# A change to a kernel

A Trainium2 kernel in raw Bass. Each change is traced through the code before it is run; then its result is given, and at the end why.

## The inputs

From the reference program:

~~~python
kernel_name = 'mk_decoder_postln_d1_seqx_r4_9c2466'
~~~

The reference program's inputs, by name, type and shape:

~~~text
x: float32 [4, 512, 512]
ctx_1024: float32 [4, 512, 256]
L0_attn_Wq: float32 [512, 512]
L0_attn_bq: float32 [512]
L0_attn_Wk: float32 [512, 512]
L0_attn_bk: float32 [512]
L0_attn_Wv: float32 [512, 512]
L0_attn_bv: float32 [512]
L0_attn_Wo: float32 [512, 512]
L0_attn_bo: float32 [512]
L0_xattn_Wq: float32 [128, 256]
L0_xattn_bq: float32 [128]
L0_xattn_Wk: float32 [128, 256]
L0_xattn_bk: float32 [128]
L0_ffn_w_gate: float32 [2048, 512]
L0_ffn_w_up: float32 [2048, 512]
L0_ffn_w_down: float32 [512, 2048]
~~~

## The kernel

This version passes the check below. Parts that the changes do not touch are left out, as marked.

~~~python
from contextlib import ExitStack
import numpy as np
import concourse.bass as bass
from concourse import mybir
F32 = mybir.dt.float32
F32R = mybir.dt.float32r
ALU = mybir.AluOpType
ACT = mybir.ActivationFunctionType
AX = mybir.AxisListType
P = 128
B, S, E = 4, 512, 512
H, D = 16, 32
CTX, DK = 256, 128
HID = 2048
ST = S // P
KT = E // P
CT = CTX // P
G = H // 4
TILES = 16
SLOTS = G * TILES
PROBS = 4
HT = HID // P
EPS = 1e-5
# ... lines 24 to 42 stand in the diff
         (("t", 3), 250, (4,), 2), (("a", 3), 252, (4,), 1)]
CHAINS = ("m0:0 c2:3 c3:4 m1:1 AV r15:0 t4:5 t5:6 m2:7 e4:3 e5:4 m3:0 e6:1 e7:2 c4:5 c5:6 t6:7 t7:3 a4:4 a5:0 o12:1 a6:2 a7:5 o13:6 "
          "e8:7 e9:3 o14:4 e10:0 e11:1 m4:2 o15:5 t8:6 t9:7 a8:3 a9:4 m5:0 u0:1 u1:2 c6:5 c7:6 a10:7 a11:3 t10:4 t11:0 m6:1 "
          "u2:2 u3:5 e12:6 e13:7 m7:3 e14:4 e15:0 m8:1 u4:2 u5:5 t12:6 t13:7 t14:3 t15:4 u6:0 a12:1 a13:2 m9:5 u7:6 u8:7 "
          "a14:3 a15:4 m10:0 u9:1 u10:2 u11:5 m11:6 u12:7 u13:2 m12:3 m13:4 m14:0 m15:1")
LENGTHS = {"c": 6, "e": 3, "t": 2, "a": 2, "u": 2, "r": 2, "m": 12, "o": 12}
FIRST_PAIR = ([("X2", n) for n in range(ST)] + [("T", 0), ("T", 1), ("B22", 0), ("T", 2), ("T", 3), ("B22", 1)] +
              [("T", n) for n in range(4, 2 * ST)])
HOPS = {"c": ((1, 2, 3), (1, 4, 8)), "t": ((1, 2), (1, 4)), "a": ((1, 2), (1, 4)), "u": ((1, 2), (1, 4)),
        "e": ((1, 2, 3), (1, 5, 10)), "m": ((1, 2, 3), (1, 9, 15)), "o": ((1, 2, 3, 5), (1, 1, 9, 15)), "r": ((1,), (1,))}
OPERANDS = {"A11": 0, "A12": 1, "A22": 2, "S1": 3, "S2": 4, "S3": 5, "S4": 6}
PRODUCTS = {"p1": ("A11", "B11"), "p2": ("A12", "B21"), "p3": ("S4", "B22"), "p4": ("A22", "T4"),
            "p5": ("S1", "T1"), "p6": ("S2", "T2"), "p7": ("S3", "T3")}
ORDER = ("p1", "p6", "p7", "p2", "p5", "p4", "p3")
SECOND_PAIR = [(name, half) for name in ("B11", "T2", "T3", "B21", "T1", "T4", "B22") for half in range(2)]
TURN = HT - 1
ROOTS = {h: (2 * ST + 2 * (h - 2), 2 * ST + 2 * (h - 2) + 1) for h in range(2, 2 + ST)}
NORMS = {h + 1: tiles for h, tiles in ROOTS.items()}
# ... lines 61 to 69 left out
def pj_bank(key, start):
    return {"q": 0, "k": 1, "r": 1, "b": 1}.get(key[0], start % TILES // 12)
def in_bank(n):
    return 0 < n
def units():
    out = []
    for n in range(GROUPS):
        out.append((("q", n), TILES * n - 29, (3, 3, 3, 3)))
        out.append((("k", n), TILES * n - 24, (4, 4, 4)))
        out.append((("r", n), TILES * n + RECIPS, (4,)))
    out.append((("b", 0), 15, (1, 1, 1, 1)))
    for b in range(B):
        for s in range(ST):
            if b or s < 2:
                out.append((("v", ST * b + s), TILES * G * b - 21 + (0, 4, 16, 20)[s], (3, 3, 3, 3)))
            out.append((("o", ST * b + s), TILES * G * b + (75, 79, 91, 95)[s], (3, 3, 3, 3)))
# ... lines 86 to 112 left out
def turned(n, u, k):
    late = (6 if k < SPLIT_QK else 4) if (n, u) == (1, 1) else 0
    return ENDS["qk"[u], n] + k + late
# ... lines 116 to 120 left out
def program(nc, ctx, d, out):
    def sb(name, shape, dt=F32, on=ctx):
        return on.enter_context(nc.sbuf_tensor(name, shape, dt))
    def sem(name):
        return ctx.enter_context(nc.semaphore(name))
    ident, mhalf, pbias = sb("ident", [P, P]), sb("mhalf", [P, 1]), sb("pbias", [P, 2])
    emax, nemax, esum, erec = (sb(n, [P, KT]) for n in ("emax", "nemax", "esum", "erec"))
    stats2, mv2, veps2, rstd2 = ([sb(f"{n}2", [P, 2 * ST, w])] for n, w in (("stats", 6), ("mv", 2), ("veps", 1), ("rstd", 1)))
    with ExitStack() as first:
        wv_hi, wv_lo = (sb(n, [P, KT, E], F32R, first) for n in ("wv_hi", "wv_lo"))
        x_raw = sb("x_raw", [P, 2, S], F32, first)
        w_hi, w_lo = (sb(n, [P, G, 2, KT, P], F32R, first) for n in ("w_hi", "w_lo"))
        xT_hi, xT_lo = (sb(n, [P, KT, S], F32R, first) for n in ("xT_hi", "xT_lo"))
        vg0 = sb("vg0", [P, ST, E], F32, first)
        cos, sin = sb("cos", [P, S], F32, first), sb("sin", [P, S], F32, first)
        raw, swp = sb("raw", [P, 2, S], F32, first), sb("swp", [P, S], F32, first)
        qk_hi = sb("qk_hi", [P, 2, S], F32R, first)
        ks0, qs0 = sb("ks0", [P, 4, S], F32R, first), sb("qs0", [P, 4, S], F32R, first)
        qs1, ks1 = sb("qs1", [P, 4, S], F32R, first), sb("ks1", [P, 4, S], F32R, first)
        prob, pT = sb("prob", [P, PROBS, S], F32, first), sb("pT", [P, 4, 10 * P], F32, first)
# ... lines 141 to 143 left out
        oT_hi, oT_lo = sb("oT_hi", [P, G, S], F32R, first), sb("oT_lo", [P, G, S], F32R, first)
        o, rb = sb("heads", [P, S], F32, first), sb("rb", [P, ST, 4, D], F32, first)
        mask, bo = sb("mask", [P, S], F32, first), sb("bo", [P, E], F32, first)
        nmax, rsum, rrec = sb("nmax", [P, 2, TILES], F32, first), sb("rsum", [P, 2, ST, 4], F32, first), sb("rrec", [P, TILES], F32, first)
        bcol = sb("bcol", [P, 3 * G], F32, first)
        stats, mv = sb("stats", [P, ST, 6], F32, first), sb("mv", [P, ST, 2], F32, first)
        rstd, veps, nmr = (sb(n, [P, ST], F32, first) for n in ("rstd", "veps", "nmr"))
    vg, qs, ks = [vg0, vg1], [qs0, qs1], [ks0, ks1]
    def cross_set(on, m):
        raw = sb(f"c_raw{m}", [P, CT, S], F32, on)
        with ExitStack() as early:
            hi, lo = sb(f"c_hi{m}", [P, CT, S], F32R, early), sb(f"c_lo{m}", [P, CT, S], F32R, early)
        e = sb(f"e{m}", [P, KT, S], F32, on)
        qk = [sb(f"{n}{m}", [P, 2, S], F32R, on) for n in ("cqk_hi", "cqk_lo")]
        x1T, att = ([sb(f"{n}_{part}{m}", [P, KT, S], F32R, on) for part in ("hi", "lo")] for n in ("x1T", "att"))
        return raw, (hi, lo), e, qk, x1T, att
# ... lines 160 to 165 left out
    t3_next, p1 = sb("t3_next", [P, ST, 2 * P]), sb("p1", [P, S])
    u2, u3, th, half, gated, gated_b = (sb(n, [P, S]) for n in ("u2", "u3", "th", "half", "gated", "gated_b"))
# ... lines 168 to 172 left out
    gates = [[sb(f"g_hi{n}", [P, 4, S], F32R), sb(f"g_lo{n}", [P, 4, S], F32R)] for n in range(2)]
    xb.append(sb("xb3", [P, ST, E]))
    x2T, x3T, t12T, t34T = ([sb(f"{n}_{m}", [P, k, S], F32R) for m in ("hi", "lo")]
# ... lines 176 to 181 left out
    wop_hi, wop_lo = [wop_hi0, wop_hi1], [wop_lo0, wop_lo1]
    wanted = {"B11": (x2T, 0), "B21": (x2T, 2), "B22": (x3T, 0), "T1": (t12T, 0), "T2": (t12T, 2), "T3": (t34T, 0), "T4": (t34T, 2)}
    fresh = {"B11": (xb[2], 0), "B21": (xb[2], 2), "B22": (xb[3], 2), "T1": (tsum[0], 0), "T2": (tsum[1], 0),
             "T3": (t3_next, 0), "T4": (tsum[1], 0)}
    flat = pT[:].rearrange("p h n -> p (h n)")
    stage = {0: flat[:, 0:2 * KT * P], 1: flat[:, 6 * KT * P:8 * KT * P], 2: flat[:, 8 * KT * P:10 * KT * P],
             3: res[:].rearrange("p s e -> p (s e)")[:, 0:2 * KT * P], "v": flat[:, 2 * KT * P:6 * KT * P],
             "o": vg1[:].rearrange("p s e -> p (s e)")}
    pj = ctx.enter_context(nc.psum_tensor("pj", [P, 2, S], F32))
    with ExitStack() as first:
        ps = first.enter_context(nc.psum_tensor("ps", [P, 2, S], F32))
        pa, pb, pc, pv = (first.enter_context(nc.psum_tensor(n, [P, S], F32)) for n in ("pa", "pb", "pc", "pv"))
    pg, pu = ctx.enter_context(nc.psum_tensor("pg", [P, S], F32)), ctx.enter_context(nc.psum_tensor("pu", [P, S], F32))
# ... lines 195 to 201 stand in the diff
    w0_in = [sem(f"w0_in{u}") for u in range(2)]
    w_in = {n: sem(f"w_in_{n}") for n in (1, 2, 3, "v", "o")}
    w_hi_done = {n: sem(f"w_hi_done_{n}") for n in (0, 1, 2, 3, "v", "o")}
    w_lo_done = {n: sem(f"w_lo_done_{n}") for n in (0, 1, 2, 3, "v", "o")}
    x0_in = [sem(f"x0_in{k}") for k in range(KT)]
    x_in = [sem(f"x_in{n}") for n in range(2)]
    xhi_done, xlo_done = sem("xhi_done"), sem("xlo_done")
    pj_full = [sem(f"pj_full{n}") for n in range(8)]
# ... lines 210 to 218 stand in the diff
    rec_done, rb_done, av_done, o_done = (sem(f"{n}_done") for n in ("rec", "rb", "av", "o"))
    r_done = sem("r_done")
    ohi_done, olo_done = sem("ohi_done"), sem("olo_done")
    res_in, res_done = sem("res_in"), sem("res_done")
    z_done, stats_done, mv_done, veps_done, rstd_done, x1_done = (
        sem(f"{n}_done") for n in ("z", "stats", "mv", "veps", "rstd", "x1"))
    x1_stored, nmr_done, spread_done, bo_done = (sem(n) for n in ("x1_stored", "nmr_done", "spread_done", "bo_done"))
    mhalf_done = sem("mhalf_done")
    p_in, p_hi_done, p_lo_done = sem("p_in"), sem("p_hi_done"), sem("p_lo_done")
    c_in, x1_in = [sem(f"c_in{n}") for n in range(2)], [sem(f"x1_in{b}") for b in range(B)]
    chi_done, clo_done = sem("chi_done"), sem("clo_done")
    cqk_moved, cqkhi_done, cqklo_done = (sem(f"cqk{n}") for n in ("_moved", "hi_done", "lo_done"))
    emax_done, nemax_done, e_done, erec_done, att_done = (
        sem(n) for n in ("emax_done", "nemax_done", "e_done", "erec_done", "att_done"))
# ... lines 233 to 250 left out
    def pair_bank(h, name):
        return six[(len(ORDER) * h + ORDER.index(name)) % 6]
    def pair_gated(h, b):
        return [g[:, 2 * (h % 2) + b, :] for g in gates[h // 2 % 2]]
    def pair_down(h):
        return [w[:, h % 2, :] for w in downs[h // 2 % 2]]
    def made(h, name):
        return len(ORDER) * h + ORDER.index(name) + 1
    def twice(h, b):
        return 2 * h + b + 1
    def buffers_free(eng, h):
        if h >= 4:
            eng.wait_ge(part_full, 2 * ST * (h // 2 - 1))
# ... lines 264 to 269 stand in the diff
    def first_pair(n):
        what, s = FIRST_PAIR[n]
        if what == "X2":
            return [v[:, :, s * P:(s + 1) * P] for v in x2T], KT
        if what == "B22":
            return [v[:, :, 2 * s * P:2 * (s + 1) * P] for v in x3T], 2
        return [v[:, :, s // 2 * P:(s // 2 + 1) * P] for v in (t12T, t34T)[s % 2]], KT
    def second_pair(n):
        name, side = SECOND_PAIR[n]
        held, k = wanted[name]
        return [v[:, k:k + 2, 2 * side * P:2 * (side + 1) * P] for v in held]
    def emptied(eng, key):
        kind, n = key
        if kind in "qk" and in_bank(n):
            eng.wait_ge(sin_done, 2 * n + "qk".index(kind) + 1)
            return
        done = {"q": raw_done[0], "k": raw_done[1], "v": v_done, "b": bo_done, "r": r_done, "o": z_done,
                "c": cqk_moved, "e": e_done, "t": t1lo_done, "a": alo_done, "m": z2_done[0], "u": t2lo_done}[kind]
        eng.wait_ge(done, n + 1)
    def o_slot(n):
        return TILES * n + (SPLIT_O if n % G or n < G else SPLIT_O + 10)
    block = ctx.enter_context(nc.Block())
    @block.sync
    def _(sp):
        def load_w(n):
            src = {"v": d["w_v"], "o": d["wo"]}[n] if n in ("v", "o") else d["w_qk"][n * P:(n + 1) * P, :]
            sp.dma_start(stage[n], src).then_inc(w_in[n], 16)
        def load_x(n):
# ... lines 298 to 328 stand in the diff
                sp.wait_ge(xlo_done, B * KT)
                sp.dma_start(p_raw[:], d["w_ctx"]).then_inc(p_in, 16)
# ... lines 331 to 337 stand in the diff
        def features(b):
            sp.wait_ge(x1_stored, 16 * (b + 1))
            if b == 0:
                full(sp, ("k", GROUPS - 1))
            elif b == 1:
# ... lines 343 to 349 stand in the diff
        def weights(h):
            if h == 0:
                full(sp, ("c", 2 * B - 1))
            elif h == 1:
                full(sp, ("a", 3 * KT - 1))
                sp.wait_ge(cqklo_done, 2 * (B - 1))
            else:
                sp.wait_ge(woplo_done, 4 * (h - 1))
                sp.wait_ge(dnlo_done, h - 1)
            j = h % HT
            sp.dma_start(f_raw[h % NR][:], d["w_ffn"][j * P:(j + 1) * P, :]).then_inc(raw_in[h % NR], 16)
# ... lines 361 to 378 stand in the diff
                sp.dma_start(prob[:, k, :], d["xT"][k * P:(k + 1) * P, :]).then_inc(x0_in[k], 16)
        load_w("v")
# ... lines 381 to 403 stand in the diff
                load_x(KT * (b + 1) + LOAD_X.index(at))
            if t >= 0 and b < B and at == 45:
                if b:
                    sp.wait_ge(x1_stored, 16 * b)
                else:
                    sp.wait_ge(w_lo_done[3], 1)
                sp.dma_start(res[:], d["x"][b * P:(b + 1) * P, :]).then_inc(res_in, 16)
            for n in range(B):
                if t == LOAD_X1[n]:
                    features(n)
                if t == LOAD_CONTEXT[n]:
                    context(n)
            for h in range(4):
# ... lines 417 to 441 left out
    def _(pe):
        def products(key):
            kind, n = key
            if kind in "qk":
                u = "qk".index(kind)
                return [(w[:, n % G, u, k, :], x[:, k, :]) for k in range(KT)
# ... lines 448 to 470 left out
            if kind in "ta":
                of = xb[n // ST] if kind == "t" else e_of[n // ST % 2]
                return [(of[:, n % ST, k * P:(k + 1) * P], ident[:]) for k in range(KT)]
            if kind == "u":
                what, s = FIRST_PAIR[n]
                if what == "X2":
                    return [(xb[0][:, s, k * P:(k + 1) * P], ident[:]) for k in range(KT)]
                if what == "B22":
                    return [(xb[1][:, r, k * P:(k + 1) * P], ident[:]) for k in (2, 3) for r in (2 * s, 2 * s + 1)]
                sums = tsum[s // 2 % 2][:].rearrange("p o m -> p (o m)")
                return [(sums[:, (4 * (s % 2) + k) * P:(4 * (s % 2) + k + 1) * P], ident[:]) for k in range(4)]
            return [(rb[:, s, :, :].rearrange("p r d -> p (r d)"), ident[:]) for s in range(ST)]
        def inputs(key, i):
            kind, n = key
            if kind in "qkv":
                of = n // G if kind in "qk" else n // ST
                if i % 3 == 0:
                    pe.wait_ge(xhi_done, KT * of + i // 3 + 1)
                if i % 3 == 2:
                    pe.wait_ge(xlo_done, KT * of + i // 3 + 1)
            if kind in "qk" and i < 2 and n < G:
                pe.wait_ge((w_hi_done, w_lo_done)[i][n], 1 if n else "qk".index(kind) + 1)
            if kind == "v" and i % 3 < 2 and n == 0:
                pe.wait_ge((w_hi_done, w_lo_done)[i % 3]["v"], i // 3 + 1)
            if kind == "o" and i % 3 == 0:
                pe.wait_ge(w_hi_done["o"], i // 3 + 1)
                pe.wait_ge(w_lo_done["o"], i // 3 + 1)
                pe.wait_ge(ohi_done, G * (n // ST) + i // 3 + 1)
# ... lines 499 to 505 stand in the diff
                    pe.wait_ge(w_in["o"], 16)
                if kind == "c":
                    pe.wait_ge(p_lo_done, 1)
                    pe.wait_ge(clo_done, n // 2 + 1)
                if kind == "e":
                    pe.wait_ge(cqkhi_done, 2 * (n // KT) + 2)
                    pe.wait_ge(cqklo_done, 2 * (n // KT) + 2)
                if kind == "t":
                    pe.wait_ge(x1_in[n // ST], 16)
                if kind == "a":
                    pe.wait_ge(att_done, n + 1)
                if kind == "m":
# ... lines 518 to 527 left out
        def unit(key, first, count):
            at, index = PLACE[key]
            pairs = products(key)
            for i in range(first, first + count):
                if i == 0 and index:
                    emptied(pe, BANKS[at][index - 1])
                if i == 0 and at == 2:
                    pe.wait_ge(o_done, min((STARTS[key] - AV) // TILES + 1, GROUPS))
                if i == 0 and at in (3, 4) and index == 0:
                    pe.wait_ge(max_done, SCORES)
                if i == 0 and at in (5, 6, 7) and index == 0:
                    pe.wait_ge((a_moved, b_moved, c_moved)[at - 5], GROUPS * ST)
                inputs(key, i)
                if key[0] in "rtau":
                    mm = pe.transpose(over[at][:, i * P:(i + 1) * P], *pairs[i])
                else:
                    mm = pe.matmul(over[at], *pairs[i], start=i == 0, stop=i == len(pairs) - 1)
            if first + count == len(pairs):
                mm.then_inc(pj_full[at], 1)
# ... lines 547 to 556 stand in the diff
            w = max(2, s + 1) * P
            pe.matmul(ps[:, t % 2, 0:w], qs[n % 2][:, r, s * P:(s + 1) * P], ks[n % 2][:, r, 0:w],
                      start=True, stop=True).then_inc(s_done, 1)
# ... lines 560 to 566 stand in the diff
            for k in range(s + 1):
                dst = (pb, pc, pb, pa)[s]
                c = (k if s else 3) * P
                mm = pe.transpose(dst[:, c:c + P], prob[:, t % PROBS, k * P:(k + 1) * P], ident[:])
            mm.then_inc(t_done, 1)
        def weighted(n):
            for moved in (a_moved, b_moved, c_moved):
                pe.wait_ge(moved, 4 * n + 4)
            pe.wait_ge(v_done, ST * (n // G) + ST)
            if n:
                pe.wait_ge(o_done, n)
            for key in BANKS[2]:
                if 0 < TILES * n + AV - STARTS[key] < TILES:
                    emptied(pe, key)
            for k, s, count, at in WEIGHTED:
                for r in range(4):
                    c = n % G * P + D * r
                    mm = pe.matmul(pv[D * r:D * r + D, s * P:(s + count) * P], vg[n // G % 2][:, k, c:c + D],
                                   pT[:, r, at * P:(at + count) * P], start=(k == 0), stop=(k == s + count - 1),
                                   tile_position=(0, D * r))
            mm.then_inc(av_done, 1)
        def three(dst, n, stationary, moving, first=True, final=True):
            for part, (a, c) in enumerate(((0, 0), (1, 0), (0, 1))):
                for k in range(n):
                    mm = pe.matmul(dst, stationary(k)[a], moving(k)[c], start=(first and part == 0 and k == 0),
                                   stop=(final and part == 2 and k == n - 1))
            return mm
        for t in range(BEGIN, END):
# ... lines 595 to 601 left out
            for n in range(GROUPS):
                if t == (TILES * n + AV if n < GROUPS - 1 else LAST_AV):
# ... lines 604 to 653 left out
        def renewed(n):
# ... lines 655 to 665 left out
            for j in range(4):
                mm = pe.transpose(pd[:, 2 + n % 2, j * P:(j + 1) * P], blocks[j], ident[:])
            mm.then_inc(t2_full, 1)
        def part(c, b, s, dst, first=True, final=True):
            cols = slice(s * P, (s + 1) * P)
            return three(dst, 2, lambda j: [g[:, cols] for g in pair_gated(2 * c + j, b)],
# ... lines 672 to 722 left out
    def _(act):
# ... lines 724 to 729 left out
        def split_x(n):
            k = n % KT
            if n < KT:
                act.wait_ge(x0_in[k], 16)
                act.copy(xT_hi[:, k, :], prob[:, k, :]).then_inc(xhi_done, 1)
            else:
                if k == 0:
                    full(act, ("k", n - 1))
                act.wait_ge(x_in[n % 2], 16 * ((n - KT) // 2 + 1))
                act.copy(xT_hi[:, k, :], x_raw[:, n % 2, :]).then_inc(xhi_done, 1)
        def project(key):
            kind, n = key
            src = over[PLACE[key][0]]
            full(act, key)
            if kind == "v":
# ... lines 745 to 754 stand in the diff
                act.activation(raw[:, u, :], src, ACT.Identity, bias=bcol[:, c:c + 1]).then_inc(raw_done[u], 1)
        def split_qk(n, u):
            act.wait_ge(rot_done, 2 * n + u + 1)
            act.copy(qk_hi[:, u, :], raw[:, u, :]).then_inc(qkhi_done, 1)
        def exp(t):
            n, i, s = t // TILES, t % TILES, ROW[t % ST]
            w = (s + 1) * P
            act.wait_ge(max_done, t + 1)
            act.activation(prob[:, t % PROBS, 0:w], prob[:, t % PROBS, 0:w], ACT.Exp, bias=nmax[:, n % 2, i:i + 1], scale=-1.0,
                           accum_out=rsum[:, n % 2, s, i // ST:i // ST + 1]).then_inc(exp_done, 1)
        def move_a(h):
            if h >= 4:
                act.wait_ge(av_done, h // 4)
# ... lines 768 to 770 left out
        def move_r(n):
            full(act, ("r", n))
# ... lines 773 to 779 left out
        def context_half(b):
# ... lines 781 to 783 left out
            if b >= 2:
                full(act, ("a", KT * (b - 1) - 1))
            act.wait_ge(c_in[b % 2], 16 * (b // 2 + 1))
            act.copy(c_parts[b % 2][0][:].rearrange("p k s -> p (k s)"), c_raw[b % 2][:].rearrange("p k s -> p (k s)")).then_inc(chi_done, 1)
        def context_move(n):
            full(act, ("c", n))
# ... lines 790 to 799 left out
        def t_half(kind, n):
            full(act, (kind, n))
            hi, done = {"t": (x1T[n // ST % 2][0], t1hi_done), "a": (att[n // KT % 2][0], ahi_done)}[kind]
            act.copy(hi[:, :, n % ST * P:(n % ST + 1) * P], over[PLACE[kind, n][0]].rearrange("p (k m) -> p k m", m=P)).then_inc(done, 1)
        def pair_input(n):
            full(act, ("u", n))
# ... lines 806 to 820 left out
        def basic_operands(h):
# ... lines 822 to 825 left out
            if h == 0:
                full(act, ("a", 3 * KT - 1))
            if h == 1:
                full(act, ("m", 3 * ST - 1))
# ... lines 830 to 834 left out
        def pair_rows(h):
            if h < 2:
                full(act, ("a", B * KT - 1))
# ... lines 838 to 897 left out
        for t in range(BEGIN, END):
# ... lines 899 to 902 left out
            for n in range(GROUPS):
                if t == hop(("r", n), 0):
                    move_r(n)
            for key, start, counts, _ in UNITS:
                if key[0] in "qkv" and t == ENDS[key]:
                    project(key)
            for n in range(GROUPS):
                for u in range(2):
                    if t == turned(n, u, SPLIT_QK):
# ... lines 912 to 921 left out
            b, at = t // (TILES * G), t % (TILES * G)
            if t >= 0 and b < B - 1 and at in SPLIT_X:
                split_x(KT * (b + 1) + SPLIT_X.index(at))
# ... lines 925 to 953 left out
    def _(dve):
        def split_w(n):
            dve.wait_ge(w_hi_done[n], 1)
            hi, lo = (w[:, n, :, :, :].rearrange("p a k m -> p (a k m)") for w in (w_hi, w_lo))
            dve.tensor_tensor(lo, stage[n], hi.bitcast(F32), ALU.subtract).then_inc(w_lo_done[n], 1)
# ... lines 959 to 962 left out
        def first_add(u):
            dve.wait_ge(cos_done, u + 1)
            dve.wait_ge(sin_done, u + 1)
            dve.tensor_tensor(raw[:, u, :], raw[:, u, :], swapped(0, u), ALU.add).then_inc(rot_done, 1)
# ... lines 967 to 969 left out
        def swapped(n, u):
            return over[PLACE["qk"[u], n][0]] if n else (pa, pb)[u][:]
        def swap(n, u):
            dve.wait_ge(raw_done[u], n + 1)
            dve.stream_shuffle(swapped(n, u), raw[:, u, :], SWAP).then_inc(swap_done, 1)
        def times_sin(n, u):
            if n:
                dve.wait_ge(rot_done, 2 * n + u)
            dve.wait_ge(swap_done, 2 * n + u + 1)
            dve.tensor_tensor(swp[:] if n else swapped(0, u), swapped(n, u), sin[:], ALU.mult).then_inc(sin_done, 1)
        def row_max(t):
            n, i, s = t // TILES, t % TILES, ROW[t % ST]
            w = (s + 1) * P
            dve.wait_ge(s_done, t + 1)
# ... lines 984 to 990 stand in the diff
        def move_b(h):
            if h >= 4:
                dve.wait_ge(av_done, h // 4)
            dve.wait_ge(t_done, ST * h + 3)
            dve.tensor_copy(pT[:, h % 4, 0:8 * P].rearrange("p (k u m) -> p u k m", u=2, m=P)[:, 0, :, :],
                            pb[:].rearrange("p (k m) -> p k m", m=P)).then_inc(b_moved, 1)
        def move_c(h):
            dve.wait_ge(t_done, ST * h + 4)
            dve.tensor_copy(pT[:, h % 4, 8 * P:10 * P], pc[:, 0:2 * P]).then_inc(c_moved, 1)
        def spread_bias():
            dve.wait_ge(const_in, 48)
            dve.tensor_copy(rb[:].rearrange("p g r d -> p g (r d)"),
# ... lines 1003 to 1009 stand in the diff
            dve.reciprocal(rrec[:], rsum[:, n % 2, :, :].rearrange("p s r -> p (s r)")).then_inc(rec_done, 1)
            dve.wait_ge(rec_done, n + 1)
            dve.tensor_copy(rb[:], rrec[:].rearrange("p (s r) -> p s r", r=4).unsqueeze(3)
                            .to_broadcast([P, ST, 4, D])).then_inc(rb_done, 1)
        def normalize(n):
            dve.wait_ge(av_done, n + 1)
            dve.wait_ge(r_done, n + 1)
            dve.tensor_tensor(o[:], pv[:], o[:], ALU.mult).then_inc(o_done, 1)
        def summed(n):
            if n % ST == 0:
                dve.wait_ge(res_done, n + ST)
            full(dve, ("o", n))
# ... lines 1022 to 1028 left out
        def energy_max(n):
            i = n % KT
            full(dve, ("e", n))
# ... lines 1032 to 1042 left out
        def t_half(kind, n):
            (hi, lo), hi_done, done = {"t": (x1T[n // ST % 2], t1hi_done, t1lo_done), "a": (att[n // KT % 2], ahi_done, alo_done)}[kind]
            cols = slice(n % ST * P, (n % ST + 1) * P)
            dve.wait_ge(hi_done, n + 1)
            dve.tensor_tensor(lo[:, :, cols], over[PLACE[kind, n][0]].rearrange("p (k m) -> p k m", m=P),
                              hi[:, :, cols].bitcast(F32), ALU.subtract).then_inc(done, 1)
        def pair_input(n):
            (hi, lo), k = first_pair(n)
# ... lines 1051 to 1053 left out
            dve.tensor_tensor(lo, over[PLACE["u", n][0]].rearrange("p (k m) -> p k m", k=k), hi.bitcast(F32),
                              ALU.subtract).then_inc(t2lo_done, 1)
        def renewed(n):
            hi, lo = second_pair(n)
            dve.wait_ge(t2hi_done, len(FIRST_PAIR) + n + 1)
            dve.tensor_tensor(lo, pd[:, 2 + n % 2, :].rearrange("p (k m) -> p k m", k=2), hi.bitcast(F32),
                              ALU.subtract).then_inc(t2lo_done, 1)
        def mixed(n):
            tile = xb[n // ST][:, n % ST, :]
            full(dve, ("m", n))
# ... lines 1064 to 1082 left out
        def pair_rows(h):
            dve.wait_ge(dnhi_done, h + 1)
            hi, lo = pair_down(h)
            dve.tensor_tensor(lo, f_raw[h % NR][:, 2 * KT * P:], hi.bitcast(F32), ALU.subtract).then_inc(dnlo_done, 1)
# ... lines 1087 to 1099 left out
        def pair_rest(h):
            dve.wait_ge(ghi_done, twice(h, 1))
            hi, lo = pair_gated(h, 1)
            dve.tensor_tensor(lo, gated_b[:], hi.bitcast(F32), ALU.subtract).then_inc(glo_b_done, 1)
        def pair_step(h):
# ... lines 1105 to 1138 left out
            dve.scalar_tensor_tensor(half[:], th[:], 1.0, pair_bank(h, "p2"), ALU.add, ALU.mult).then_inc(gate_read, 1)
# ... lines 1140 to 1155 left out
            dve.scalar_tensor_tensor(gated[:], half[:], 0.5, pair_bank(h, "p4"), ALU.mult, ALU.mult).then_inc(gated_done, 1)
# ... lines 1157 to 1172 left out
            dve.scalar_tensor_tensor(half[:], th[:], 1.0, pair_bank(h, "p3"), ALU.add, ALU.mult).then_inc(gate_read, 1)
# ... lines 1174 to 1177 left out
            dve.scalar_tensor_tensor(gated_b[:], half[:], 0.5, pair_bank(h, "p5"), ALU.mult, ALU.mult).then_inc(gated_done, 1)
# ... lines 1179 to 1193 left out
        for t in range(BEGIN, END):
# ... lines 1195 to 1200 left out
            if t >= AV and (t - AV) % TILES == 0 and (t - AV) // TILES < GROUPS:
                recips((t - AV) // TILES)
            for n in range(GROUPS):
                for u in range(2):
                    if n and t == turned(n, u, ROTATE):
                        swap(n, u)
                    if n and t == turned(n, u, ROTATE + 1):
# ... lines 1208 to 1215 left out
            for n in range(GROUPS):
                if t == (TILES * n + NORMALIZE if n < GROUPS - 1 else hop(("r", n), 0) + 3):
# ... lines 1218 to 1255 left out
    def _(pool):
        def times_cos(n, u):
            pool.wait_ge(swap_done, 2 * n + u + 1)
            pool.tensor_tensor(raw[:, u, :], raw[:, u, :], cos[:], ALU.mult).then_inc(cos_done, 1)
        def add(n, u):
            pool.wait_ge(cos_done, 2 * n + u + 1)
            pool.wait_ge(sin_done, 2 * n + u + 1)
            pool.tensor_tensor(raw[:, u, :], raw[:, u, :], swp[:], ALU.add).then_inc(rot_done, 1)
        def split_qk(n, u):
            pool.wait_ge(qkhi_done, 2 * n + u + 1)
            pool.tensor_tensor(raw[:, u, :].bitcast(F32R), raw[:, u, :], qk_hi[:, u, :].bitcast(F32),
                               ALU.subtract).then_inc(qklo_done, 1)
        def split_o(n):
            g = n % G
            pool.wait_ge(o_done, n + 1)
            if n >= G and g == 0:
                full(pool, ("o", ST * (n // G) - 1))
# ... lines 1273 to 1279 left out
        def split_w(n, k):
# ... lines 1281 to 1284 left out
            else:
                hi, lo = (w[:, n, :, :, :].rearrange("p a k m -> p (a k m)") for w in (w_hi, w_lo))
                pool.tensor_tensor(lo, stage[n], hi.bitcast(F32), ALU.subtract).then_inc(w_lo_done[n], 1)
        def residual(b):
# ... lines 1289 to 1291 left out
            for s in range(ST):
                pool.tensor_tensor(res[:, s, :], res[:, s, :], bo[:], ALU.add).then_inc(res_done, 1)
# ... lines 1294 to 1301 left out
        def context_rest(b):
# ... lines 1303 to 1306 left out
            if b == 1:
                pool.wait_ge(s_done, TILES * (GROUPS - 1))
            pool.wait_ge(chi_done, b + 1)
            hi, lo = c_parts[b % 2]
            pool.tensor_tensor(lo[:].rearrange("p k s -> p (k s)"), c_raw[b % 2][:].rearrange("p k s -> p (k s)"),
                               hi[:].rearrange("p k s -> p (k s)").bitcast(F32), ALU.subtract).then_inc(clo_done, 1)
        def context_query(n):
            hi, lo = cqk[n // 2 % 2]
            pool.wait_ge(cqkhi_done, n + 1)
            pool.tensor_tensor(lo[:, n % 2, :], c_raw[n // 2 % 2][:, n % 2, :], hi[:, n % 2, :].bitcast(F32),
# ... lines 1317 to 1339 left out
        def sums(s):
# ... lines 1341 to 1344 left out
            if s >= 2:
                full(pool, ("u", FIRST_PAIR.index(("T", 2 * (s - 2) + 1))))
# ... lines 1347 to 1352 left out
        def next_sums(k):
# ... lines 1354 to 1357 left out
            for s in range(ST):
# ... lines 1359 to 1362 left out
                dst, a, c = ((tsum[0][:, s, :], low3, low2), (t3_next[:, s, :], high3, low3),
                             (tsum[1][:, s, :], high3, tsum[0][:, s, :]), (tsum[1][:, s, :], tsum[1][:, s, :], high2))[k]
                pool.tensor_tensor(dst, a, c, ALU.subtract).then_inc(tnext_done, 1)
        def weight_sums(h):
# ... lines 1367 to 1372 left out
            else:
                full(pool, ("e", B * KT - 1))
# ... lines 1375 to 1380 left out
        def operands(h):
            raw_w = f_raw[h % NR]
            hi, lo = wop_hi[h % 2][:].bitcast(F32), wop_lo[h % 2]
            pool.wait_ge(wophi_done, 3 * h + 1)
            if h >= 2:
                pool.wait_ge(product_done, made(h - 2, "p3"))
            pool.tensor_tensor(lo[:, 0:2, :], raw_w[:, 0:4 * P].rearrange("p (o m) -> p o m", o=2), hi[:, 0:2, :],
                               ALU.subtract).then_inc(woplo_done, 1)
            pool.wait_ge(wophi_done, 3 * h + 2)
            pool.tensor_tensor(lo[:, 2, :], raw_w[:, 6 * P:8 * P], hi[:, 2, :], ALU.subtract).then_inc(woplo_done, 1)
            pool.wait_ge(wophi_done, 3 * h + 3)
            for k in (0, 2):
                pool.tensor_tensor(lo[:, 3 + k:5 + k, :], wsum[:, k:k + 2, :], hi[:, 3 + k:5 + k, :],
                                   ALU.subtract).then_inc(woplo_done, 1)
        def pair_rest(h, b):
            pool.wait_ge(ghi_done, twice(h, b))
# ... lines 1397 to 1402 stand in the diff
            for n in range(B * ST):
                if t == hop(("o", n), 2):
                    root1(n)
            for n in range(GROUPS):
                for u in range(2):
                    if t == turned(n, u, ROTATE):
                        times_cos(n, u)
                    if n and t == turned(n, u, ADD):
                        add(n, u)
                    if t == turned(n, u, SPLIT_QK) + (n == 0):
                        split_qk(n, u)
                if t == (o_slot(n) if n < GROUPS - 1 else hop(("r", n), 0) + 7):
                    split_o(n)
            b, at = t // (TILES * G), t % (TILES * G)
            if t >= 0 and b < B - 1 and at in SPLIT_X:
                split_x(KT * (b + 1) + SPLIT_X.index(at))
# ... lines 1419 to 1453 left out
                    root(n)
            if TURN - 3 <= h < TURN:
                next_sums(h - TURN + 3)
            if h in (HT + 2, HT + 3):
                for s in range(ST):
                    last_root(ST * (h - HT - 2) + s)
        pair_rest(NH - 1, 1)
        for n in range(2 * ST):
            last_root(2 * ST + n)
def layouts(a):
    def tiles(w):
        return w.reshape(-1, P, w.shape[1]).transpose(1, 0, 2)
    pos = np.arange(S, dtype=np.float32)
# ... lines 1467 to 1485 stand in the diff
        "cT": a["ctx_1024"].reshape(B, S, CT, P).transpose(0, 3, 2, 1).reshape(B * P, CT * S),
        "w_ctx": np.stack([tiles(a[f"L0_xattn_W{n}"].T) for n in "qk"]).transpose(1, 0, 2, 3).reshape(P, 2 * CT * DK),
        "bctx": np.stack([a["L0_xattn_bq"], a["L0_xattn_bk"]]).T,
        "w_ffn": np.concatenate(
            [w.reshape(HT, P, KT, P).transpose(0, 3, 2, 1).reshape(HT, P, KT * P)
             for w in (a["L0_ffn_w_gate"], a["L0_ffn_w_up"])] +
            [a["L0_ffn_w_down"].T.reshape(HT, P, E)], axis=2).reshape(HT * P, 2 * KT * P + E),
    }
def kernel(**inputs):
    import concourse.bacc as bacc
    from concourse.bass_utils import run_bass_kernel_spmd
    nc = bacc.Bacc("TRN2", target_bir_lowering=False, num_devices=1)
    arrays, d = {}, {}
    for name, a in layouts({k: np.asarray(v) for k, v in inputs.items()}).items():
        a = np.ascontiguousarray(a)
        arrays[f"in_{name}"] = a
        d[name] = nc.dram_tensor(f"in_{name}", a.shape, F32, kind="ExternalInput").ap()
    out = nc.dram_tensor("out", (B * P, ST * E), F32, kind="ExternalOutput").ap()
    decoder_layer(nc, d, out)
    got = run_bass_kernel_spmd(nc, [arrays], core_ids=[0]).results[0]["out"]
    return got.reshape(B, P, ST, E).transpose(0, 2, 1, 3).reshape(B, S, E)
~~~

## The check

Each version is built for the chip and then run in the instruction-level simulator with its race detector on. The run must end, and the outputs must be finite and agree with the reference within bounds. A version can fail by a data race, a semaphore race, a deadlock, NaN or inf, wrong values, a read of memory that it has not written, or a refusal by the build. The simulator fills memory that was never written with NaN and refuses most reads of bytes that still belong to an earlier tile. The race detector takes semaphore waits and drains, with what follows from them, as order. Queue order serves between TensorE's matmuls and transposes, except in the row-tile case below; on another engine it does not order a compute instruction's write after an earlier compute instruction's read, whatever the distance. It also counts as data races, when nothing orders them, two engines on one PSUM bank and 32-partition quadrant, reads included; two matmuls from different row tiles of one tiling mode into one bank and quadrant; and two Pool instructions in which different Q7 cores both read or both write the same 16 partitions, the cores being counted from each operand's start partition. A wait on an engine's compute instruction covers its earlier compute instructions. Most reads of SBUF or PSUM bytes last written under another tensor's name are refused, padding included.

## Change 1, to the kernel above

~~~diff
--- before.py
+++ after.py
@@ -24,19 +24,20 @@
 MASKED = -1e30
 LAG = 3
 ROW = (3, 2, 0, 1)
-SWAP = [i ^ 1 for i in range(32)]
+SWAP = [i ^ 4 for i in range(32)]
 GROUPS = B * G
 SCORES = GROUPS * TILES
 PAIRS = B // 2
 NH = PAIRS * HT
 NR = 2
 ROTATE, ADD, SPLIT_QK = 1, 3, 5
+FIRST_HEADS = (-12, 1, 5)
 AV, RECIPS, NORMALIZE, SPLIT_O = 20, 21, 25, 26
 BEGIN = -29
 SPLIT_W = {(1, 0): (-22, -20), (2, 0): (-11, -11), (3, 0): (17, 17)}
 SPLIT_LATE = {("o", 0): 18, ("o", 1): 20, ("o", 2): 22, ("o", 3): 24}
-LOAD_X = (10, 11, 30, 32)
-SPLIT_X = (29, 31, 34, 36)
+LOAD_X = (10, 11, 30, 31)
+SPLIT_X = (29, 30, 33, 35)
 CROSS = [(("c", 0), 224, (6,), 0), (("c", 1), 228, (6,), 0), (("t", 0), 232, (4,), 1), (("e", 0), 234, (3,), 0),
          (("t", 1), 235, (4,), 2), (("e", 1), 236, (3,), 1), (("e", 2), 239, (3,), 0), (("t", 2), 239, (4,), 2),
          (("e", 3), 241, (3,), 1), (("a", 0), 243, (4,), 0), (("a", 1), 247, (4,), 0), (("a", 2), 248, (4,), 1),
@@ -195,7 +196,6 @@
     pd = ctx.enter_context(nc.psum_tensor("pd", [P, ST, E], F32))
     over = [pj[:, 0, :], pj[:, 1, :], pv[:], ps[:, 0, :], ps[:, 1, :], pa[:], pb[:], pc[:]]
     six = [pg[:], pu[:], pj[:, 0, :], pj[:, 1, :], pd[:, 0, :], pd[:, 1, :]]
-    scratch = nc.dram_tensor("qk_scratch", (GROUPS * 4 * P, S), F32, kind="Internal").ap()
     x1_dram = nc.dram_tensor("x1_scratch", (B * P, ST * E), F32, kind="Internal").ap()
     WEIGHTED = [(0, 0, 1, 6), (0, 1, 1, 8), (1, 1, 1, 9), (0, 2, 2, 0), (1, 2, 2, 2), (2, 2, 2, 4), (3, 3, 1, 7)]
     const_in, late_in = sem("const_in"), sem("late_in")
@@ -210,9 +210,9 @@
     raw_done = [sem(f"raw_done{u}") for u in range(2)]
     swap_done, sin_done, cos_done, rot_done = (sem(f"{n}_done") for n in ("swap", "sin", "cos", "rot"))
     qkhi_done, qklo_done = sem("qkhi_done"), sem("qklo_done")
-    stored = [sem(f"stored{u}") for u in range(2)]
-    stacked = [sem(f"stacked{u}") for u in range(2)]
-    first_q, first_k = [sem(f"first_q{r}") for r in range(2)], [sem(f"first_k{r}") for r in range(4)]
+    q_stacked, k_stacked = ([sem(f"{u}_stacked{n}") for n in range(2)] for u in "qk")
+    bo_in, mask_done = sem("bo_in"), sem("mask_done")
+    first_q, first_k = [sem(f"first_q{r}") for r in range(4)], [sem(f"first_k{r}") for r in range(4)]
     v_done = sem("v_done")
     s_done, max_done, exp_done, t_done = (sem(f"{n}_done") for n in ("s", "max", "exp", "t"))
     a_moved, b_moved, c_moved = (sem(f"{n}_moved") for n in "abc")
@@ -264,6 +264,12 @@
     def tail_bank(n):
         return (pair_bank(NH - 1, "p2"), pair_bank(NH - 1, "p4"), pair_bank(NH - 1, "p3"), pair_bank(NH - 1, "p5"),
                 pd[:, 2, :], pd[:, 3, :], pair_bank(NH - 1, "p6"), pair_bank(NH - 1, "p7"))[n]
+    def sources_free(eng, u, n):
+        if n == 1:
+            for loaded in (first_q, first_k)[u]:
+                eng.wait_ge(loaded, 64)
+        else:
+            eng.wait_ge((q_stacked, k_stacked)[u][(n - 1) % 2], 64 * (n // 2))
     def full(eng, key):
         at, index = PLACE[key]
         eng.wait_ge(pj_full[at], index + 1)
@@ -298,31 +304,23 @@
             if n >= KT + 2:
                 sp.wait_ge(xlo_done, n - 1)
             sp.dma_start(x_raw[:, n % 2, :], d["xT"][n * P:(n + 1) * P, :]).then_inc(x_in[n % 2], 16)
-        def store(n, u, lo):
-            rows = (4 * n + 2 * lo + u) * P
-            if n == 0:
-                sp.wait_ge((qkhi_done, qklo_done)[lo], u + 1)
+        def half(u, lo):
+            return raw[:, u, :] if lo else qk_hi[:, u, :].bitcast(F32)
+        def first_head(r, u, lo):
+            sp.wait_ge((qkhi_done, qklo_done)[lo], u + 1)
+            for j in range(4):
+                if lo == (j // 2 if u == 0 else j % 2):
+                    head = raw[r:P:4, u, :] if lo else qk_hi[r:P:4, u, :].bitcast(F32)
+                    sp.dma_start((qs0, ks0)[u][D * j:D * j + D, r, :].bitcast(F32), head).then_inc((first_q, first_k)[u][r], 16)
+        def stack(n, u):
+            if n >= 2 and u == 0:
+                sp.wait_ge(s_done, TILES * (n - 1))
+            for lo in range(2):
+                sp.wait_ge((qkhi_done, qklo_done)[lo], 2 * n + u + 1)
                 for j in range(4):
                     if lo == (j // 2 if u == 0 else j % 2):
-                        head = raw[0:D, u, :] if lo else qk_hi[0:D, u, :].bitcast(F32)
-                        sp.dma_start((qs0, ks0)[u][D * j:D * j + D, 0, :].bitcast(F32), head).then_inc((first_q, first_k)[u][0], 16)
-            if lo:
-                sp.wait_ge(qklo_done, 2 * n + u + 1)
-                sp.dma_start(scratch[rows:rows + P, :], raw[:, u, :]).then_inc(stored[u], 16)
-            else:
-                sp.wait_ge(qkhi_done, 2 * n + u + 1)
-                sp.dma_start(scratch[rows:rows + P, :], qk_hi[:, u, :].bitcast(F32)).then_inc(stored[u], 16)
-        def stack(n):
-            if n >= 2:
-                sp.wait_ge(s_done, TILES * (n - 1))
-            for u in range(2):
-                sp.wait_ge(stored[u], 32 * (n + 1))
-                for j in range(4):
-                    lo = j // 2 if u == 0 else j % 2
-                    rows = (4 * n + 2 * lo + u) * P
-                    dst = (qs, ks)[u]
-                    sp.dma_start(dst[n % 2][D * j:D * j + D, :, :].bitcast(F32),
-                                 scratch[rows:rows + P, :].rearrange("(r d) s -> d r s", d=D)).then_inc(stacked[n % 2], 16)
+                        sp.dma_start((qs, ks)[u][n % 2][D * j:D * j + D, :, :].bitcast(F32),
+                                     half(u, lo)).then_inc((q_stacked, k_stacked)[u][n % 2], 16)
         def context(b):
             if b == 0:
                 full(sp, ("v", B * ST - 1))
@@ -331,7 +329,7 @@
                 sp.dma_start(pbias[:], d["bctx"]).then_inc(p_in, 16)
             elif b == 1:
                 for u in range(2):
-                    sp.wait_ge(stored[u], 32 * GROUPS)
+                    sources_free(sp, u, GROUPS)
             else:
                 sp.wait_ge(cqklo_done, 2 * (b - 1))
             sp.dma_start(c_raw[b % 2][:], d["cT"][b * P:(b + 1) * P, :]).then_inc(c_in[b % 2], 16)
@@ -343,7 +341,7 @@
                 sp.wait_ge(av_done, GROUPS - G)
             elif b == 2:
                 for u in range(2):
-                    sp.wait_ge(stored[u], 32 * GROUPS)
+                    sources_free(sp, u, GROUPS)
             else:
                 sp.wait_ge(av_done, GROUPS)
             sp.dma_start(xb[b][:], x1_dram[b * P:(b + 1) * P, :]).then_inc(x1_in[b], 16)
@@ -361,18 +359,6 @@
         def finished_rows(b):
             sp.wait_ge(tile_done, ST * (b + 1))
             sp.dma_start(out[b * P:(b + 1) * P, :], xb[b][:]).then_inc(out_done, 16)
-        def first_stack():
-            for u in range(2):
-                sp.wait_ge(stored[u], 32)
-                for r in range(1, 2 if u == 0 else 4):
-                    for j in range(4):
-                        rows = (2 * (j // 2 if u == 0 else j % 2) + u) * P
-                        if u == 0:
-                            sp.dma_start(qs0[D * j:D * j + D, 1:4, :].bitcast(F32),
-                                         scratch[rows + D:rows + P, :].rearrange("(r d) s -> d r s", d=D)).then_inc(first_q[1], 16)
-                        else:
-                            sp.dma_start(ks0[D * j:D * j + D, r, :].bitcast(F32),
-                                         scratch[rows + D * r:rows + D * r + D, :]).then_inc(first_k[r], 16)
         for u in range(2):
             sp.dma_start(stage[0][:, u * KT * P:(u + 1) * KT * P], d["w_qk"][0:P, u * KT * P:(u + 1) * KT * P]).then_inc(w0_in[u], 16)
             for k in (2 * u, 2 * u + 1):
@@ -381,23 +367,26 @@
         for dst, name in ((bcol, "bcol"), (cos, "cos"), (sin, "sin")):
             sp.dma_start(dst[:], d[name]).then_inc(const_in, 16)
         load_w(1)
-        for dst, name in ((ident, "ident"), (mask, "mask"), (bo, "bo")):
-            sp.dma_start(dst[:], d[name]).then_inc(late_in, 16)
+        sp.dma_start(ident[:], d["ident"]).then_inc(late_in, 16)
+        sp.dma_start(mask[:, S - P:S], d["mask"]).then_inc(late_in, 16)
         load_w(2)
         for t in range(BEGIN, END):
             for n in range(GROUPS):
                 for u in range(2):
-                    if t == turned(n, u, SPLIT_QK):
-                        store(n, u, 0)
-                    if t == turned(n, u, SPLIT_QK + 1):
-                        store(n, u, 1)
-                if t == TILES * n - (11 if n == 1 else 13):
-                    if n:
-                        stack(n)
-                    else:
-                        first_stack()
-            if t == 5:
+                    if n == 0 and t == turned(n, u, SPLIT_QK):
+                        first_head(0, u, 0)
+                    if n == 0 and t == turned(n, u, SPLIT_QK + 1):
+                        first_head(0, u, 1)
+                    if t == (turned(n, u, SPLIT_QK + 1) if n == 1 else TILES * n - 16) and n:
+                        stack(n, u)
+            for r in range(1, 4):
+                if t == FIRST_HEADS[r - 1]:
+                    for u in range(2):
+                        first_head(r, u, 0)
+                        first_head(r, u, 1)
+            if t == 6:
                 load_w("o")
+                sp.dma_start(bo[:], d["bo"]).then_inc(bo_in, 16)
                 load_w(3)
             b, at = t // (TILES * G), t % (TILES * G)
             if t >= 0 and b < B - 1 and at in LOAD_X:
@@ -499,7 +488,7 @@
                 pe.wait_ge(olo_done, G * (n // ST) + i // 3 + 1)
             if kind == "r":
                 pe.wait_ge(rb_done, n + 1)
-                pe.wait_ge(late_in, 48)
+                pe.wait_ge(late_in, 32)
             if i == 0:
                 if kind == "b":
                     pe.wait_ge(spread_done, 1)
@@ -547,10 +536,10 @@
         def scores(t):
             n, r, s = t // TILES, t % TILES // ST, ROW[t % ST]
             if t % TILES == 0 and n:
-                pe.wait_ge(stacked[n % 2], 128 * ((n + 1) // 2))
+                pe.wait_ge(q_stacked[n % 2], 64 * ((n + 1) // 2))
+                pe.wait_ge(k_stacked[n % 2], 64 * ((n + 1) // 2))
             if n == 0 and t % ST == 0:
-                if r < 2:
-                    pe.wait_ge(first_q[r], 64)
+                pe.wait_ge(first_q[r], 64)
                 pe.wait_ge(first_k[r], 64)
             if t >= 2:
                 pe.wait_ge(max_done, t - 1)
@@ -560,7 +549,7 @@
         def transposes(t):
             h, s = t // ST, ROW[t % ST]
             if t == 0:
-                pe.wait_ge(late_in, 48)
+                pe.wait_ge(late_in, 32)
             pe.wait_ge(exp_done, t + 1)
             if h and s:
                 pe.wait_ge((c_moved, b_moved, a_moved)[s - 1], h)
@@ -745,10 +734,8 @@
                 act.copy(vg[n // ST % 2][:, n % ST, :], src).then_inc(v_done, 1)
             else:
                 u = "qk".index(kind)
-                if n == 1:
-                    act.wait_ge((first_q, first_k)[u][0], 64)
                 if n:
-                    act.wait_ge(stored[u], 32 * n)
+                    sources_free(act, u, n)
                 else:
                     act.wait_ge(const_in, 48)
                 c = 3 * (n % G) + u
@@ -984,7 +971,8 @@
             if t >= PROBS:
                 dve.wait_ge(t_done, t + 1 - PROBS)
             elif t == 0:
-                dve.wait_ge(late_in, 48)
+                dve.wait_ge(late_in, 32)
+                dve.wait_ge(mask_done, 1)
                 dve.wait_ge(xlo_done, KT)
             dve.tensor_tensor_reduce(prob[:, t % PROBS, 0:w], ps[:, t % 2, 0:w], mask[:, S - w:S], -D ** -0.5, 3e38,
                                      ALU.add, ALU.min, accum_out=nmax[:, n % 2, i:i + 1]).then_inc(max_done, 1)
@@ -1003,7 +991,7 @@
                             bcol[:].rearrange("p (g n) -> p g n", n=3)[:, :, 2:3].to_broadcast([P, G, P])).then_inc(spread_done, 1)
         def add_bias():
             full(dve, ("b", 0))
-            dve.wait_ge(late_in, 48)
+            dve.wait_ge(bo_in, 16)
             dve.tensor_tensor(bo[:], over[PLACE["b", 0][0]], bo[:], ALU.add).then_inc(bo_done, 1)
         def recips(n):
             dve.wait_ge(exp_done, TILES * (n + 1))
@@ -1397,6 +1385,7 @@
             hi, lo = pair_gated(h, b)
             pool.tensor_tensor(lo, (gated, gated_b)[b][:], hi.bitcast(F32), ALU.subtract).then_inc((glo_done, glo_b_done)[b], 1)
         pool.memset(mhalf[:], -0.5).then_inc(mhalf_done, 1)
+        pool.memset(mask[:, 0:S - P], 0.0).then_inc(mask_done, 1)
         pool.wait_ge(mhalf_done, 1)
         pool.wait_ge(const_in, 48)
         for t in range(BEGIN, END):
@@ -1467,19 +1456,20 @@
     theta = np.power(np.float32(10000.0), -np.arange(0, D, 2, dtype=np.float32) / D)
     def halves(w):
         return w.reshape(P, KT, G, P)
-    angle = pos[None, :] * np.tile(np.repeat(theta, 2), 4)[:, None]
-    sign = np.tile(np.array([-1.0, 1.0], np.float32), P // 2)[:, None]
-    mask = np.zeros((P, S), np.float32)
-    mask[:, S - P:] = np.triu(np.full((P, P), MASKED, np.float32), 1)
+    def by_dim(w):
+        return w.reshape(*w.shape[:-1], 4, D).swapaxes(-1, -2).reshape(w.shape)
+    angle = pos[None, :] * np.repeat(theta, 8)[:, None]
+    sign = np.tile(np.repeat(np.array([-1.0, 1.0], np.float32), 4), D // 2)[:, None]
+    mask = np.triu(np.full((P, P), MASKED, np.float32), 1)
     x = a["x"]
-    qk = np.stack([halves(tiles(a[f"L0_attn_W{n}"])) for n in "qk"])
+    qk = np.stack([by_dim(halves(tiles(a[f"L0_attn_W{n}"]))) for n in "qk"])
     return {
         "xT": x.reshape(B, S, KT, P).transpose(0, 2, 3, 1).reshape(B * KT * P, S),
         "x": x.reshape(B, ST, P, E).transpose(0, 2, 1, 3).reshape(B * P, ST * E),
         "w_qk": qk.transpose(3, 1, 0, 2, 4).reshape(G * P, 2 * KT * P),
         "w_v": tiles(a["L0_attn_Wv"]).reshape(P, KT * E),
         "wo": tiles(a["L0_attn_Wo"]).reshape(P, KT * E),
-        "bcol": np.stack([a[f"L0_attn_b{n}"].reshape(G, P) for n in "qkv"]).transpose(2, 1, 0).reshape(P, 3 * G),
+        "bcol": np.stack([by_dim(a[f"L0_attn_b{n}"].reshape(G, P)) if n in "qk" else a[f"L0_attn_b{n}"].reshape(G, P) for n in "qkv"]).transpose(2, 1, 0).reshape(P, 3 * G),
         "bo": np.broadcast_to(a["L0_attn_bo"], (P, E)),
         "cos": np.cos(angle), "sin": np.sin(angle) * sign,
         "mask": mask, "ident": np.eye(P, dtype=np.float32),
~~~

### Trace

Step 1, the hunks in order.
- Constants: `SWAP` becomes `i ^ 4`; `FIRST_HEADS = (-12, 1, 5)` is new; `LOAD_X` and `SPLIT_X` shift by one slot in places.
- The DRAM tensor `scratch` is removed.
- Semaphores: `stored` and `stacked` go; `q_stacked[2]`, `k_stacked[2]`, `bo_in`, `mask_done` come; `first_q` grows to 4.
- `sources_free(eng, u, n)` is new.
- SP: `store`/`first_stack` become `half`, `first_head`, and `stack(n, u)`, which copy SBUF to SBUF.
- `context`, `features`: waits on `stored` become `sources_free`.
- SP preamble: `ident` and 128 columns of `mask` on `late_in`; `bo` moves to t = 6 on `bo_in`.
- SP loop: new slots for the heads and stacks.
- PE: waits of 32 on `late_in`, per-head waits, `q_stacked`/`k_stacked` waits.
- ACT `project`: `sources_free(act, u, n)` for n > 0.
- DVE: `late_in` 32, `mask_done`, `bo_in`. Pool: memset of `mask[:, 0:S - P]`.
- `layouts`: `by_dim`, new angle, sign and mask.

Step 2, layout. Does the new row order agree everywhere? `by_dim` takes column 32r+d to 4d+r. The rotary partner d^1 is therefore p^4, inside a group of 32, as `SWAP` has it. Theta for row p is theta[d//2] = theta[p//8], and `np.repeat(theta, 8)` gives 16*8 = 128 rows. The sign is four times -1, then four times +1, 16 times over: even d negative, as before. `bcol` permutes q and k only; column 2 stays for `spread_bias`. The layout is consistent.

Step 3, the copies. `stack` writes `[D*j:D*j+D, :, :]`, which is [32, 4, 512], from `raw[:, u, :]`, [128, 512]. Flat order on the destination is (d, r, s); source row 4d+r gives the same order. Each dim 0 steps whole partitions, and no later dim does, so the DMA warning about later dims is not met. Different shapes with equal counts already occur in `sp.dma_start(xb[b][:], x1_dram[...])`. `raw[r:P:4, u, :]` is 32 partitions stepping 4 in dim 0 into [32, 512]. It delivers rows 4d+r for head r, which is right.

Step 4, stack counts. Each `stack(n, u)` sends four DMAs, two per `lo`, so 64 per semaphore. Scores wait `64 * ((n + 1) // 2)`: n=1 gives 64 on slot 1, n=2 gives 64 on slot 0 (n=0 uses `first_*`), n=3 gives 128, n=15 gives 512. Increments on slot 1 by n=15 are 8*64 = 512. `sources_free` at n=2 asks slot 1 for 64, at n=3 slot 0 for 64, at n=16 slot 1 for 512. These counts agree.

Step 5, mask, ident and bo. `late_in` now receives two increments of 16, and every printed wait is 32. The mask is the diagonal block in columns 384:512 by DMA, and the memset fills 0:384; the two ranges are disjoint. DVE waits for both at t == 0. `bo` is read by `add_bias` after `bo_in` 16. The values and coverage are right, provided SP reaches t = 6.

Step 6, first heads. Each (r, u) sends two DMAs for hi and two for lo, giving 64 in `first_q[r]` and `first_k[r]`. Head 0 is sent at the split slots of n=0. Head 1 is sent in SP's iteration t = -12, head 2 in t = 1, head 3 in t = 5. PE needs head 2 at t = 8 and head 3 at t = 12. That looks like enough lead, but who else waits for these semaphores?

Step 7, the reuse of `raw`. ACT's `project(("q", 1))` now runs `sources_free(act, 0, 1)`:
`for loaded in (first_q, first_k)[u]: eng.wait_ge(loaded, 64)`.
That covers all four heads, so before `raw[:, 0, :]` is overwritten for n=1, SP must have issued heads 2 and 3. The protection itself is necessary, since heads 2 and 3 still read `raw` and `qk_hi` of n=0.

Step 8, where is SP at that time? Unit ("q", 1) starts at 16 - 29 = -13 with counts (3, 3, 3, 3), so it covers -13 to -10. The construction of `ENDS` is left out; by those counts it is -10 or -9. `turned(1, 0, SPLIT_QK + 1)` is then -4 or -3, with `late` zero because (n, u) is (1, 0). SP's line
`if t == (turned(n, u, SPLIT_QK + 1) if n == 1 else TILES * n - 16) and n: stack(n, u)`
calls `stack(1, 0)` in that iteration, before t = 1 and t = 5.

Step 9, what does `stack(1, 0)` wait for? Its first wait is `sp.wait_ge(qkhi_done, 3)`. `qkhi_done` gets one for (0, 0), one for (0, 1), and the third only from ACT's `split_qk(1, 0)`. That call stands in ACT's program after `project(("q", 1))`, and it also waits `rot_done` 3, which needs the rotated `raw` of n=1. ACT stands in `project(("q", 1))` on `first_q[2] >= 64`. The only increments of `first_q[2]` come from `first_head(2, 0, ...)` at SP's t = 1, behind the blocked wait. The cycle is SP → `qkhi_done` → ACT → `first_q[2]` → SP.

Step 10, can anything break the cycle? Could a different `ENDS` help? `stack(1, 0)` would have to come after t = 5, since it stands before the heads loop in the same iteration; that needs `ENDS["q", 1]` of 0 or more, ten slots past the printed start with four counts. The old code ran its `stack(1)` at t = 5, and `late` shifts only the k side, which fits an early q. Could another engine issue the heads? `first_head` exists on SP only. The slots are program positions, not times, so no delay releases SP. This is independent of timing.

Step 11, remaining places. With `LOAD_X` index 3 at 31, `load_x(7)` waits `xlo_done` 6, supplied by the split at 30; no new cycle there. `load_x(6)` at 30 waits 5, supplied by the split at 29. The memset on Pool touches no shared bytes in flight. Before the halt, head 0 and head 1 copies of n=0 wait `qkhi_done` and `qklo_done`, and `raw` of n=0 is not overwritten, so no unordered access appears earlier.

Step 12, weighing. Layout, shapes, counts and mask hold. The placement of heads 2 and 3 in SP's program, after a wait that depends on their own completion, stops SP and ACT on every schedule before any score of group 1. Residual doubt lies in the unseen `ENDS` and in whether the build takes the reshaped SBUF copies. The forecast is a deadlock.

Verdict before the run: it deadlocks (chance of passing: 5 in 100).

### Result

The version deadlocked.

~~~text
DeadlockException: Deadlock detected!
simulate(): machine quiescent with 7 timeline(s) still parked — deadlock:
  Core 0: ACT waits for SP, SP waits for ACT.
  Core 0: ACT is stuck at I-7818 (EventSemaphore, just before kernel.py:742): first_q2 (Sem153) is 0 and must be >= 64. SP I-97 (DMACopy, kernel.py:314) would add 16, but comes 4 instructions after I-91, where SP is stuck; 3 more instructions would add to it.
  Core 0: SP is stuck at I-91 (DMACopy, kernel.py:322): qkhi_done (Sem143) is 2 and must be >= 3. ACT I-7827 (TensorCopy, kernel.py:745) would add 1, but comes 5 instructions after I-7818, where ACT is stuck; 29 more instructions would add to it.
  Core 0: DVE is stuck at I-9841 (StreamShuffle, kernel.py:961): raw_done0 (Sem137) is 1 and must be >= 2. ACT I-7819 (Activation, kernel.py:742) would add 1, but comes 1 instruction after I-7818, where ACT is stuck; 14 more instructions would add to it.
  Core 0: PL is stuck at I-13324 (TensorTensor, kernel.py:1247): swap_done (Sem139) is 2 and must be >= 3. DVE I-9841 (StreamShuffle, kernel.py:961) would add 1, but DVE is stuck at it; 29 more instructions would add to it.
  Core 0: PE is stuck at I-638 (EventSemaphore, just before kernel.py:533): sin_done (Sem140) is 2 and must be >= 3. DVE I-9844 (TensorTensor, kernel.py:966) would add 1, but comes 2 instructions after I-9841, where DVE is stuck; 29 more instructions would add to it.
~~~

## Trying a fix

Steps 7 to 9 found this fault: ACT waits for `first_q2`, 0 of 64, in `sources_free`, while SP stands in `stack(1, 0)` on `qkhi_done`, 2 of 3. A repair can issue heads 2 and 3 before that stack. The line at fault is `FIRST_HEADS`; the wait itself protects their sources.

~~~diff
--- before.py
+++ after.py
@@ -32,5 +32,5 @@
 NR = 2
 ROTATE, ADD, SPLIT_QK = 1, 3, 5
-FIRST_HEADS = (-12, 1, 5)
+FIRST_HEADS = (-12, -11, -10)
 AV, RECIPS, NORMALIZE, SPLIT_O = 20, 21, 25, 26
 BEGIN = -29
~~~

Heads 1 to 3 now precede `stack(1, 0)`, likely at t = -4 or -3, and wait only for group 0's splits, which ACT and Pool finish without group 1. Each of the eight semaphores still receives 64, so both projections of group 1 can proceed. The unchanged waits still protect `raw` and `qk_hi`. The remaining risk is a second fault hidden by the early halt, such as a later stack slot or a left-out use of the new layout. Chance of passing: 80 in 100.

The patched version passed the check.

The pass confirms that issuing heads 2 and 3 before `stack(1, 0)` breaks the cycle; the patched version was not run on a chip. The patch cures the fault and keeps the SBUF-to-SBUF copies and every wait. It gives up the later slots of heads 2 and 3, t = 1 and 5. Moving both `stack(1, u)` calls behind t = 5 would be another place to mend, untested.

## Why change 1 failed

The deciding rule comes from the code: each engine meets its waits in program order, so an increment placed after a blocked wait does not happen while that wait is unmet.

Before the change, `project` for group 1 waited for head 0's copies and for `stored[u]` at 32. Heads 1 to 3 were read from `scratch`, so their copies did not hold `raw` or `qk_hi`.

A chip would hang too: the Trainium skill's page on debugging hangs names unsatisfiable semaphore waits as a cause. Not run.

The trace in hindsight. Step 9 decided it, after steps 7 and 8.

Step 10 is false in one number: "ten slots past the printed start with four counts". The printed start of ("q", 1) is 16 - 29 = -13, so an `ENDS` of 0 lies thirteen slots past it; ten is the distance from -10. The argument stands.

Steps 8 and 10 rested on the left-out construction of `ENDS`. The first result settles that `stack(1, 0)` comes before head 2's copies. It also shows the build took the reshaped SBUF copies, which step 12 left open. The patched version's pass bears out the layout, counts and mask of steps 2 to 5 within the check.

To carry over. When a wait that frees a buffer is widened to cover later copies, find where the issuing engine sends those copies, and check that it meets no earlier wait on work that follows the widened one.
